# A change to a kernel

A Trainium2 kernel in raw Bass. Each change is traced through the code before it is run; then its result is given, and at the end why.

## The inputs

From the reference program:

~~~python
kernel_name = 'mk_adaln_d4_jaxref_r8_23a7aa'
~~~

The reference program's inputs, by name, type and shape:

~~~text
L0_attn_x: float32 [16, 256, 128]
L0_attn_wqkv: float32 [3072, 128]
L0_attn_wo: float32 [128, 1024]
L0_attn_q_norm_w: float32 [64]
L0_attn_k_norm_w: float32 [64]
L0_ffn_Wg: float32 [8, 128]
L0_ffn_W1: float32 [8, 256, 128]
L0_ffn_b1: float32 [8, 256]
L0_ffn_W2: float32 [8, 256, 128]
L0_ffn_b2: float32 [8, 256]
L0_ffn_W3: float32 [8, 128, 256]
L0_ffn_b3: float32 [8, 128]
L0_c: float32 [16, 128]
L0_wmod: float32 [128, 768]
L1_attn_emb_weight: float32 [32, 16]
L1_attn_qkv_w: float32 [3072, 128]
L1_attn_o_w: float32 [128, 1024]
L1_ffn_Wq: float32 [128, 128]
L1_ffn_bq: float32 [128]
L1_ffn_Wk: float32 [128, 128]
L1_ffn_bk: float32 [128]
L1_ffn_Wv: float32 [128, 128]
L1_ffn_bv: float32 [128]
L1_ffn_Wo: float32 [128, 128]
L1_ffn_bo: float32 [128]
L1_ffn_gW: float32 [128, 8]
L1_ffn_gb: float32 [8]
L1_ffn_W1: float32 [8, 128, 256]
L1_ffn_b1: float32 [8, 256]
L1_ffn_W2: float32 [8, 256, 128]
L1_ffn_b2: float32 [8, 128]
L1_ffn_ln1_g: float32 [128]
L1_ffn_ln1_b: float32 [128]
L1_ffn_ln2_g: float32 [128]
L1_ffn_ln2_b: float32 [128]
L1_c: float32 [16, 128]
L1_wmod: float32 [128, 768]
L2_attn_qw: float16 [128, 128]
L2_attn_kw: float16 [128, 128]
L2_attn_vw: float16 [128, 128]
L2_attn_ow: float16 [128, 128]
L2_ffn_gate_w: float32 [16, 128]
L2_ffn_gate_b: float32 [16]
L2_ffn_We1: float32 [16, 128, 64]
L2_ffn_be1: float32 [16, 64]
L2_ffn_We2: float32 [16, 64, 128]
L2_ffn_be2: float32 [16, 128]
L2_ffn_We3: float32 [16, 128, 64]
L2_ffn_be3: float32 [16, 64]
L2_ffn_ws1: float32 [128, 128]
L2_ffn_bs1: float32 [128]
L2_ffn_ws2: float32 [128, 128]
L2_ffn_bs2: float32 [128]
L2_ffn_ws3: float32 [128, 128]
L2_ffn_bs3: float32 [128]
L2_c: float32 [16, 128]
L2_wmod: float32 [128, 768]
L3_attn_W_qkv: float32 [128, 384]
L3_attn_b_qkv: float32 [384]
L3_attn_W_out: float32 [128, 128]
L3_attn_b_out: float32 [128]
L3_ffn_W_r: float32 [128, 128]
L3_ffn_W_k: float32 [128, 128]
L3_ffn_W_v: float32 [128, 128]
L3_ffn_mu_r: float32 [128]
L3_ffn_mu_k: float32 [128]
L3_c: float32 [16, 128]
L3_wmod: float32 [128, 768]
~~~

## The kernel

This version passes the check below. Parts that the changes do not touch are left out, as marked.

~~~python
import numpy as np
import concourse.bass as bass
from concourse import mybir
from contextlib import ExitStack
from itertools import cycle
from dataclasses import dataclass
from typing import Callable
F32 = mybir.dt.float32
F16 = mybir.dt.float16
BF16 = mybir.dt.bfloat16
ALU = mybir.AluOpType
ACT = mybir.ActivationFunctionType
# ... lines 13 to 16 left out
        self.sem, self.n = sem, 0
    def up(self):
        self.n += 1
        return 1
class Bank:
    def __init__(self, t, full, free):
        self.t, self.full, self.free, self.n = t, full, free, 0
# ... lines 24 to 28 left out
        self.t, self.full, self.free, self.n, self.before = t, full, free, n, n - 1
# ... lines 30 to 37 left out
class Guest:
    steps: int
    take: Callable
# ... lines 41 to 53 left out
def program(nc, dr, out, stages=STAGES):
    ctx = ExitStack()
    with ctx:
        sem = lambda n: ctx.enter_context(nc.semaphore(n))
        NB = 48960
        big = ctx.enter_context(nc.sbuf_tensor("big", [128, NB], F32))
        PALL = ctx.enter_context(nc.psum_tensor("pb", [128, 4096], F32))
        banks = [PALL[:, 512 * i:512 * i + 512] for i in range(8)]
        BK = [Bank(banks[i], sem(f"full{i}"), sem(f"free{i}")) for i in range(8)]
        top = [0]
        def place(n):
            top[0] = base + n
        def alloc(n):
            o = top[0]
            top[0] += n
            assert top[0] <= NB, top[0]
            return big[:, o:o + n]
# ... lines 71 to 74 left out
        mask16 = alloc(14 * 64).bitcast(F16)
        MASKS = mask16.bitcast(BF16).rearrange("p (k c) -> p k c", k=14)
# ... lines 77 to 82 stand in the diff
        MODS = [alloc(4 * 16).rearrange("p (k b) -> p k b", k=4) for _ in range(2)]
        GA = alloc(16 * 256).rearrange("p (b k) -> p b k", b=16)
        st = alloc(8 * 6).rearrange("p (k s) -> p k s", k=8)
# ... lines 86 to 88 left out
        HT = [alloc(512) for _ in range(2)]
# ... lines 90 to 96 left out
        base = top[0]
        raw_at = base + 6144
        GT = EPS[:, 32:48]
        passing = big[:, base + 12288:base + 13328]
# ... lines 101 to 107 left out
        ld_wa, ld_wf, ld_wm, ld_wi, ld_tri = (sem(f"ld_{n}") for n in ("wa", "wf", "wm", "wi", "tri"))
# ... lines 109 to 120 left out
        def act(e, o, i, f, bias=0.0, scale=1.0):
            return e.activation(o, i, f, bias=bias, scale=scale)
# ... lines 123 to 147 left out
        class Norm:
            def __init__(self, own_v, own_g, mod, which, slots, r0, two_slots=False, tiles=None, same_order=False):
                self.ready = (lambda c: 4 * c + 4) if same_order else (lambda c: max(self.tiles(c)) + 1)
                self.tiles = tiles or (lambda c: range(4 * c, 4 * c + 4))
                self.ov, self.og, self.mod, self.which, self.slots, self.r0 = own_v, own_g, mod, which, slots, r0
                self.c0 = chunks[0]
                chunks[0] += 8
                self.two = two_slots
                self.last = norms[-1] if norms else None
# ... lines 157 to 165 left out
            def rstd(self, e, c):
                e.wait_ge(mean_made, self.c0 + c + 1)
                rstd_gpsimd(e, self.og, 4, self.slot(c), rstd_made)
            def normed(self, e, c, i0=0, i1=4, half=None):
                if i0 == 0 and not half:
                    e.wait_ge(rstd_made, self.c0 + c + 1)
# ... lines 172 to 182 left out
            def turn(self, e, c):
                s = self.slots["ln", c]
                e.wait_ge(normed_made, self.c0 + c + 1)
# ... lines 186 to 214 left out
        def start_up():
            def sync(e):
                e.dma_start(CT, dr["c0"]).then_inc(ld_wm, 16)
                e.dma_start(WM, dr["wmod0"]).then_inc(ld_wm, 16)
# ... lines 219 to 236 left out
        class Modulation:
# ... lines 238 to 240 left out
            def tensor(self, e, ug, uc):
                e.wait_ge(ld_wm, 32 * (self.k + 1))
# ... lines 243 to 253 left out
            def scalar(self, e):
                e.wait_ge(ld_wm, 32 * (self.k + 1))
                act(e, self.sc, CT, ACT.Silu).then_inc(silu_made, 1)
# ... lines 257 to 287 left out
        class Opening:
            def __init__(self):
                self.m = Modulation(0, big[:, base:base + 16], TMPS, big[:, base + 16:base + 272])
# ... lines 291 to 316 left out
        pair_scored, pair_maxed, pair_exped, pair_turned = (sem(f"pair_{n}") for n in ("scored", "maxed", "exped", "turned"))
        even_out, odd_out, pair_valued = sem("even_out"), sem("odd_out"), sem("pair_valued")
        chunk_out, chunk_scaled = sem("chunk_out"), sem("chunk_scaled")
        recip_made, st_recip, ld_recip = sem("recip_made"), sem("st_recip"), sem("ld_recip")
        wides = [0]
        def wide_attention(layer, opening=None):
            causal = layer == 0
            top[0] = base
            own_v, own_g = Own(sem(f"wide_v{layer}")), Own(sem(f"wide_g{layer}"))
            Wv = WA[:, 0:3072]
            WO = WA[:, 3072:4096].rearrange("p (j c) -> p j c", j=8)
            QKV = [alloc(6144) for _ in range(2)]
            Qb = [a[:, 0:2048].rearrange("p (j t) -> p j t", j=8) for a in QKV]
            KT = [a[:, 2048:4096].rearrange("p (j t) -> p j t", j=8) for a in QKV]
# ... lines 331 to 337 stand in the diff
            SM = [alloc(32) for _ in range(2)]
            RC = alloc(32)
            RT = alloc(128)
            if causal:
                SQ = [WI[:, 0:512], alloc(512)]
                QR = [WF[:, 512 * i:512 * i + 512] for i in range(12)]
                T2 = [alloc(512) for _ in range(4)]
                HALF = alloc(32)
                TAB = WI[:, 512:1024].rearrange("p (k t d) -> p k t d", k=4, t=2)
                SS = [alloc(64) for _ in range(3)]
                MX = [alloc(4) for _ in range(2)]
            else:
                U = WF[:, 0:16 * 384].rearrange("p (h m) -> p h m", h=16)
                raw = big[:, raw_at:raw_at + 6144]
            p0, r0, b0, c0 = 128 * wides[0], residuals[0], 16 * wides[0], 64 * wides[0]
            wides[0] += 1
            residuals[0] += 32
            ring = BK[5:8]
# ... lines 356 to 370 stand in the diff
                    return (a + 1) // 2
                return a // 2 + 1 if 2 * (ahead - 1) <= a < 14 and a % 2 == 0 else None
# ... lines 373 to 379 stand in the diff
                        step(-1, a, a - ahead + 1, u)
            def take_tick(t, a, b, u, ring=ring):
                if 0 <= a < 16:
                    take("project", a, u, ring=ring)
                if causal and 0 <= b < 16:
                    take("turn", b, u, ring=ring)
# ... lines 386 to 393 stand in the diff
                if turned_in(a, u) is not None:
                    take("ln", turned_in(a, u), ring=ring)
            norm = Norm(own_v, own_g, MODS[layer % 2], 0, slots, r0)
# ... lines 397 to 415 left out
            def v_writable(e, b):
                if b >= 2:
                    e.wait_ge(pair_valued, p0 + 8 * (b - 1))
            def block(n):
                return n // 4, (n // 2) % 2, n % 2
            def tensor_project(e, a, u):
# ... lines 422 to 426 left out
                s = slots["project", a, u]
# ... lines 428 to 435 left out
            def tensor_turn(e, b, n):
                if not causal or not 0 <= b < 16:
                    return
                s = slots["turn", b, n]
# ... lines 440 to 447 left out
            def tensor_sums(e, t):
                for step, c in posts(t):
                    if step == "turn":
                        s = slots[step, c]
# ... lines 452 to 459 stand in the diff
                        s = slots[step, c]
                        e.wait_ge(chunk_scaled, c0 + 4 * c + 4)
                        bk = fill(e, s)
                        for j in range(8):
                            x = mm(e, bk[:, 0:128], OT[(4 * c + j // 2) % 6][:, j % 2, 128 * qt:128 * qt + 128], WO[:, j, :],
                                   j == 0, j == 7)
                        x.then_inc(s.full, 1)
                if turned_in(a, u) is not None:
                    norm.turn(e, turned_in(a, u))
            def tensor_v(e, b, n):
                tile, half = n // 2, n % 2
                s = slots["v", b, n]
                bk = fill(e, s)
                mm(e, bk[:, :], h_of(b)[:, 128 * tile:128 * tile + 128], Wv[:, 2048 + 512 * half:2560 + 512 * half],
                   True, True).then_inc(s.full, 1)
# ... lines 475 to 481 stand in the diff
                    e.wait_ge(even_out, p0 + p - 1)
                    e.wait_ge(odd_out, p0 + p - 1)
                bank = [banks[2 * (p % 2) + i] for i in range(2)]
# ... lines 485 to 491 left out
                for qt in range(2):
                    w = 128 if causal and qt == 0 else 256
                    at = 0 if qt == 0 else width - 256
                    for i in range(2):
                        rows = slice(64 * i, 64 * i + 64)
                        t = mm(e, bank[i][:, at:at + w], Qb[b % 2][rows, j, 128 * qt:128 * qt + 128], KT[b % 2][rows, j, 0:w],
                               not causal, True)
                t.then_inc(pair_scored, 1)
            def turn(e, p):
                e.wait_ge(pair_exped, p0 + p + 1)
                for i in range(2):
                    for blk in range(width // 128):
                        at = width // 128 * i + (blk if causal else 2 * (blk % 2) + blk // 2)
                        for half in range(2):
                            rows = slice(64 * half, 64 * half + 64)
                            t = e.transpose(banks[2 * (p % 2) + half][:, 64 * at:64 * at + 64],
                                            PS[p % 2][rows, i, 128 * blk:128 * blk + 128], IDF[rows, rows])
# ... lines 509 to 518 stand in the diff
                    e.wait_ge(chunk_out, c0 + c)
                o = banks[4]
                for kb in range(2):
# ... lines 522 to 528 stand in the diff
                tensor_turn(e, b, u)
                tensor_extra(e, t, a, b, u)
            def tensor_hosted(e, i):
                if i == 0:
                    e.wait_ge(ld_wa, 16 * (layer + 1))
                hosted_step(i, lambda *at: tensor_prepare(e, *at))
            def tensor(e):
                if causal:
                    e.wait_ge(ld_small, 16)
                    begun(lambda *at: tensor_prepare(e, *at), stop=0)
                    e.wait_ge(ld_wq, 16)
                    begun(lambda *at: tensor_prepare(e, *at), 0, 1)
                    opening.tensor_table(e)
                    e.wait_ge(ld_wa, 16 * (layer + 1))
                    begun(lambda *at: tensor_prepare(e, *at), 1)
# ... lines 544 to 553 left out
                for t in range(last):
# ... lines 555 to 558 left out
                    tensor_extra(e, t, a, b, u)
                    if t < 128:
# ... lines 561 to 567 stand in the diff
            h3 = lambda a: a.rearrange("p (h d) -> p h d", h=8)
            def vector_project(e, a, u):
                if not 0 <= a < 16:
                    return
                s = slots["project", a, u]
                if causal:
                    N = 8 * a + u
                    qk, tile, half = block(u)
                    if N >= 12:
                        v = slots["turn", (N - 12) // 8, (N - 12) % 8]
# ... lines 578 to 589 left out
            def vector_squares(e, a, u):
                if not causal or not 0 <= a < 16:
                    return
                s = slots["project", a, u]
# ... lines 594 to 597 left out
            def vector_spread(e, t):
                for step, c in posts(t):
                    if step == "turn":
                        s = slots["turn", c]
                        bk = empty(e, s)
                        if c:
                            e.wait_ge(st_recip, 16 * (b0 + c))
                        e.tensor_copy(RT[0:32, :], bk[0:32, 0:128]).then_inc(s.free, 1)
            def vector_sums(e, t):
                for step, c in posts(t):
                    if step == "recip":
                        e.wait_ge(pair_exped, p0 + 8 * c + 8)
                        if c:
                            s = slots["turn", c - 1]
                            e.wait_ge(s.full, s.n)
                        e.reciprocal(RC, SM[c % 2]).then_inc(recip_made, 1)
            def vector_extra(e, t, a, b, u):
                for step, c in posts(t):
                    if step in ("c0", "c1"):
                        qt = 2 * c + int(step[1])
                        s = slots[step, c]
                        bk = empty(e, s)
# ... lines 620 to 627 stand in the diff
                        norm.stats(e, c)
                    elif u in (3, 4):
                        norm.normed(e, c, 2 * u - 6, 2 * u - 4)
            def vector_v(e, b, n):
                tile, half = n // 2, n % 2
                s = slots["v", b, n]
                bk = empty(e, s)
                v_writable(e, b)
                e.tensor_copy(VB[b % 2][:, tile, 8 * half:8 * half + 8, :],
                              bk[:, :].rearrange("p (h d) -> p h d", h=8)).then_inc(s.free, 1)
            def rowmax(e, p):
                s, nm, mx = p % 2, NM[p % 2], MX[p % 2]
# ... lines 640 to 646 left out
                e.tensor_reduce(mx[:, 2:4], two[:, :, 128:384], AXX, ALU.max, negate=True).then_inc(own_v.sem, own_v.up())
                e.wait_ge(own_v.sem, own_v.n)
                e.tensor_tensor(nm.rearrange("p (t i) -> p t i", t=2), mx.rearrange("p (t i) -> p t i", t=2), rstd_q(p // 8)[:, :, 2 * (p % 8):2 * (p % 8) + 2],
                                ALU.mult).then_inc(pair_maxed, 1)
            def rstd_q(b):
                return SS[b % 3][:, 0:32].rearrange("p (t h) -> p t h", t=2)
            def biased_rowmax(e, p):
                j, nm, ps = p % 8, NM[p % 2], PS[p % 2]
# ... lines 655 to 657 left out
                for i in range(2):
                    for qt in range(2):
# ... lines 660 to 672 stand in the diff
                vector_squares(e, a, u)
            def vector_begun(e):
                behind = []
                def step(t, a, b, u):
# ... lines 677 to 680 left out
                    for at in behind:
                        vector_squares(e, *at)
                    behind[:] = [(a, u)]
                begun(step, 0)
                for at in behind:
                    vector_squares(e, *at)
            def vector(e):
                if causal:
                    e.memset(HALF, -0.5).then_inc(own_v.sem, own_v.up())
# ... lines 690 to 697 left out
                    t.then_inc(own_v.sem, own_v.up())
                    e.wait_ge(own_v.sem, own_v.n)
                    e.tensor_scalar(TAB[:, 0:2, :, :], TAB[:, 0:2, :, :], 0.125, None, ALU.mult).then_inc(own_v.sem, own_v.up())
                    norm.normed(e, 0)
                    e.wait_ge(own_v.sem, own_v.n)
# ... lines 703 to 707 left out
                for t in range(last):
# ... lines 709 to 720 left out
                        e.wait_ge(pair_turned, p0 + t)
                        e.tensor_copy(*turned_out(t - 1, 0)).then_inc(even_out, 1)
# ... lines 723 to 728 stand in the diff
                bk = empty(e, s)
                v_writable(e, b)
                act(e, VB[b % 2][:, tile, 8 * half:8 * half + 8, :], bk[:, :].rearrange("p (h d) -> p h d", h=8),
                    ACT.Copy).then_inc(s.free, 1)
            def scalar_project(e, a, u):
                if not 0 <= a < 16:
                    return
                s = slots["project", a, u]
# ... lines 737 to 742 left out
                elif u % 2 == 0:
                    bk = empty(e, s)
                    qk_writable(e, a)
                    act(e, Qb[a % 2][:, u, :], bk[:, 0:256], ACT.Copy, scale=0.125)
                    act(e, KT[a % 2][:, u, :], bk[:, 256:512], ACT.Copy).then_inc(s.free, 1)
            def scalar_turn(e, b, u):
                if causal and 0 <= b < 16:
                    qk, tile, half = block(u)
                    s = slots["turn", b, u]
                    bk = empty(e, s)
                    qk_writable(e, b)
# ... lines 754 to 761 stand in the diff
                        s = slots["v", 2 * c - 3, 3]
                        e.wait_ge(s.full, s.n)
                    elif c == 0 and hosted:
                        start.ht_free(e)
# ... lines 766 to 785 stand in the diff
                scalar_project(e, a, u)
                scalar_extra(e, a, b, u)
            def scalar(e):
                if causal:
                    begun(lambda *at: scalar_prepare(e, *at))
# ... lines 791 to 795 left out
                for t in range(last):
# ... lines 797 to 806 left out
                    if 0 <= t - 2 < 128 and t % 2 == 1:
                        c = (t - 2) // 2
                        e.wait_ge(pair_valued, p0 + t - 1)
                        if c >= 6:
                            v = slots["c1", (c - 6) // 4]
                            e.wait_ge(v.full, v.n)
                        act(e, OT[c % 6], banks[4].rearrange("p (j t) -> p j t", j=2), ACT.Copy).then_inc(chunk_out, 1)
# ... lines 814 to 821 left out
            def gpsimd_rstd(e, b, qk):
                half = SS[b % 3][:, 32 * qk:32 * qk + 32]
                e.wait_ge(ssq_made, 8 * b + 4 * qk + 4)
                e.tensor_scalar(half, half, 1.0 / 64, 1e-6, ALU.mult, ALU.add).then_inc(own_g.sem, own_g.up())
# ... lines 826 to 831 stand in the diff
                    if 2 <= u < 6:
                        n = u + 2
# ... lines 834 to 840 left out
                    if u == 6:
                        gpsimd_rstd(e, a, 0)
# ... lines 843 to 856 stand in the diff
                        residual_gpsimd(e, r0 + qt, qt)
            def gpsimd(e):
                if causal:
                    begun(lambda *at: gpsimd_tick(e, *at))
                for t in range(last):
                    gpsimd_tick(e, t, t // 8 + ahead, t // 8 + 1, t % 8)
                    if 0 <= t - guests_at < guest.steps:
                        guest.gpsimd(e, t - guests_at)
            def sync(e):
# ... lines 866 to 873 stand in the diff
                    if b0 + b >= 2:
                        e.wait_ge(ld_recip, 32 * (b0 + b - 1))
                    e.dma_start(dr["recip"][b % 2], RT[0:32, :]).then_inc(st_recip, 16)
                    e.wait_ge(st_recip, 16 * (b0 + b + 1))
                    if b:
                        e.wait_ge(chunk_scaled, c0 + 4 * b)
                    for i in range(2):
                        src = bass.AP(dr["recip"].tensor, (b % 2) * 4096 + 256 * i, [[0, 64], [512, 8], [1, 256]])
                        e.dma_start(R[64 * i:64 * i + 64, :, :], src).then_inc(ld_recip, 16)
                    if b == 14:
                        if causal:
                            s = slots["turn", 15, 7]
# ... lines 886 to 888 left out
            def tail_sync(e):
                s = slots["c1", 15]
                e.wait_ge(s.full, s.n)
            start = Guest(8, lambda i: hosted_step(i, lambda *at: take_tick(*at, ring=BK[6:8])),
                          tensor_hosted,
# ... lines 894 to 900 stand in the diff
                         lambda e, i: None,
                         lambda e, i: gpsimd_tick(e, 128 + left[i], 16, 17, left[i]), tail_sync)
            _, guest = yield start, tail
# ... lines 904 to 907 left out
            guest.mem_free = lambda e: e.wait_ge(pair_valued, p0 + 120)
# ... lines 909 to 912 left out
            for t in range(last):
                take_tick(t, t // 8 + ahead, t // 8 + 1, t % 8)
                if 0 <= t - guests_at < guest.steps:
                    guest.take(t - guests_at)
# ... lines 917 to 925 left out
        def keep_top2(e, own, src, n, E, tri, dst, w1, w2):
# ... lines 927 to 933 left out
            at = own.n
            e.tensor_tensor(a, other, mine, ALU.is_gt).then_inc(own.sem, own.up())
            e.wait_ge(own.sem, at)
# ... lines 937 to 958 left out
        def moe(k, E, X1=None):
# ... lines 960 to 962 left out
            some = lambda n: [alloc(512) for _ in range(n)]
# ... lines 964 to 1007 left out
            R = 17 if pairs else E
            nunit = 9 if pairs else E
            nf = 1 if pairs else 2
            T = 8 * nunit
            c0 = moe_chunks[0]
# ... lines 1013 to 1019 left out
            def take(ring, *key):
                r = rings[ring]
                slots[key] = r[taken[ring] % len(r)].use()
                taken[ring] += 1
            if k == 0:
                pieces = ["stats", "normed", "turn", "logits", "gate", "spread", "seed"]
                at = {p: i + 1 for i, p in enumerate(pieces)}
            elif k == 1:
                pieces = ["x1", "logits", "gate", "spread", "seed"]
                at = dict(zip(pieces, (0, 1, 3, 6, 7)))
            else:
                pieces = ["stats", "normed", "turn", "logits", "gate", "groups", "top_a", "top_b"]
                at = dict(zip(pieces, (0, 1, 3, 4, 5, 6, 7, 8)))
# ... lines 1033 to 1041 left out
            def steps(t):
                c, u = t // nunit, t % nunit
                found = [(c + ahead, p) for p in pieces if at[p] == u and c + ahead < 8]
                if pairs and t >= 9 and u == 2 and c + ahead - 1 < 8:
                    found = [(c + ahead - 1, "spread")] + found
# ... lines 1047 to 1069 left out
            def tensor_piece(e, c, p):
# ... lines 1071 to 1087 left out
                elif p == "spread":
                    u = slots["spread", c]
                    e.wait_ge(combined, c0 + c + 1)
# ... lines 1091 to 1172 left out
            def vector_gate(e, c):
                glv, gpv, gkv, cm = v3(gl), v3(gp), v3(gk), v3(CMB[c % nr])
                w1, w2 = works(c)
                if k == 0:
                    keep_top2(e, own, glv, 4, E, TRI8, gkv, w1, w2)
                    e.wait_ge(exp_made, c0 + c + 1)
# ... lines 1179 to 1186 left out
                e.wait_ge(exp_made, c0 + c + 1)
# ... lines 1188 to 1213 left out
            def vector_groups(e, c):
# ... lines 1215 to 1219 left out
                kb = kg.unsqueeze(2).to_broadcast([128, 16, 4])
                gf = gl.rearrange("p (g a) -> p g a", g=16)
                e.tensor_tensor(gf, gf, kb, ALU.mult).then_inc(own.sem, own.up())
# ... lines 1223 to 1225 left out
                e.tensor_tensor(gf, gf, kb, ALU.add).then_inc(own.sem, own.up())
# ... lines 1227 to 1296 left out
            def vector_down(e, t):
                c, u = t // nunit, t % nunit
                s = c % nr
                if pairs:
                    if u == 8:
                        e.wait_ge(summed, 9 * c + 9)
                        for i in range(4):
                            n = r0 + 4 * c + i
                            residual_vector(e, n, tiles(c)[i], banks[4 + c % 2][:, 128 * i:128 * i + 128], 128).then_inc(gated, 1)
# ... lines 1306 to 1374 left out
            def scalar_piece(e, c, p):
# ... lines 1376 to 1389 left out
                elif p == "gate":
                    e.wait_ge(shifted, c0 + c + 1)
                    act(e, gp[:, 0:4 * E], gp[:, 0:4 * E], ACT.Exp).then_inc(exp_made, 1)
# ... lines 1393 to 1548 left out
        MX = [alloc(24) for _ in range(2)]
# ... lines 1550 to 1577 left out
        class Parts:
            def __init__(self, own, p0, pairs, wait_qk):
                self.own, self.p0, self.pairs, self.wait_qk, self.b0 = own, p0, pairs, wait_qk, split_n[0]
                split_n[0] += 16
            def gpsimd(self, e, b):
                i, own = b % 2, self.own
                self.wait_qk(e, b)
                if self.b0 + b >= 2:
                    e.wait_ge(parts_sent[i], 16 * COPIES_OUT * ((self.b0 + b) // 2))
                e.tensor_copy(PARTS[i][:, 0, :], QKB[i]).then_inc(part1, 1)
                e.wait_ge(part1, self.b0 + b + 1)
                if self.b0 + b:
                    e.wait_ge(part3, self.b0 + b)
# ... lines 1591 to 1593 left out
                e.wait_ge(part2, self.b0 + b + 1)
# ... lines 1595 to 1650 left out
        def narrow_attention(k):
# ... lines 1652 to 1671 left out
            width = 384 if causal else 512
# ... lines 1673 to 1687 left out
            ring = BK[5:8]
# ... lines 1689 to 1691 left out
            last = 128 + 9
            guests_at = 126 if k == 1 else 98
            def steps(t):
                b, i = t // 8 + 2, t % 8
                c = (b + 2 - b % 2) // 2
                found = []
# ... lines 1698 to 1713 left out
            def posts(t):
                return [(step, (t - late) // 8) for step, late in (("back0", 17), ("back1", 17), ("a", 19), ("c", 21), ("z", 22), ("d", 24))
                        if t >= late and (t - late) % 8 == 0 and (t - late) // 8 < 16]
            def neg(t):
                return [(t - 7) // 4] if t >= 7 and (t - 7) % 4 == 0 and (t - 7) // 4 < 32 else []
            def take(*key, ring=ring):
                slots[key] = ring[taken[0] % len(ring)].use()
                taken[0] += 1
# ... lines 1722 to 1761 left out
            def scores_t(e, p):
# ... lines 1763 to 1781 left out
                for kb in range(2):
                    q0 = 128 if causal and kb else 0
# ... lines 1784 to 1788 left out
            def value(e, g):
                b = g // 4
                if g % 4 == 0:
                    s = slots["v", b]
                    e.wait_ge(s.free, s.n)
                if g % 2 == 0 and g >= 2:
                    e.wait_ge(o_out, o0 + g // 2)
                e.wait_ge(exped, p0 + 2 * g + 2)
                o = banks[4]
                for kb in range(2):
                    q0 = 128 if causal and kb else 0
                    for c in range(4):
                        u = 4 * g + c
                        v = 144 * kb + 9 * (u % 16)
                        t = mm(e, o[32 * c:32 * c + 32, 256 * (g % 2) + q0:256 * (g % 2) + 256], VR[b % 4][:, v:v + 32],
                               PT[(2 * g + c // 2) % 4][:, c % 2, 256 * kb:256 * kb + 256 - q0], kb == 0, kb == 1)
                t.then_inc(valued, 1)
# ... lines 1806 to 1884 left out
            def vector_piece(e, b, p):
# ... lines 1886 to 1895 left out
                elif p in ("qk0", "qk1"):
# ... lines 1897 to 1905 left out
                    if b >= 2 and not qk:
                        e.wait_ge(part3, parts.b0 + b - 1)
# ... lines 1908 to 1985 left out
            def scalar_piece(e, b, p):
# ... lines 1987 to 1994 left out
                elif p == "qk0" and not causal:
                    s = slots[p, b]
                    bk = empty(e, s)
                    if b >= 2:
                        e.wait_ge(part3, parts.b0 + b - 1)
# ... lines 2000 to 2014 left out
            def scalar(e):
                for t in range(last):
                    p = t - lag
                    if 0 <= p < 128:
# ... lines 2019 to 2022 left out
                        act(e, PT[p % 4][:, :, 0:width], two[:, :, 0:width], ACT.Exp).then_inc(exped, 1)
                    for g in value_at(t):
                        if g % 2 == 1:
# ... lines 2026 to 2030 left out
                            act(e, OV[b % 2][:, (g // 2) % 2, :], banks[4], ACT.Copy).then_inc(o_out, 1)
# ... lines 2032 to 2037 left out
                    for step, b in posts(t):
# ... lines 2039 to 2080 left out
            def gpsimd(e):
                e.wait_ge(pads_made, k)
                for t in range(last):
# ... lines 2084 to 2087 left out
                    for step, b in posts(t):
# ... lines 2089 to 2097 left out
            def sync(e):
                if k == 2:
                    tail.sync(e)
                    e.dma_start(CT, dr["c3"]).then_inc(ld_wm, 16)
                    e.dma_start(WM, dr["wmod3"]).then_inc(ld_wm, 16)
# ... lines 2103 to 2105 left out
                for b in range(2, 16):
                    parts.out(e, b)
# ... lines 2108 to 2113 stand in the diff
                        e.wait_ge(gated, 32 * k)
                        second_gates(e, k)
# ... lines 2116 to 2125 left out
            own_end = Guest(4, lambda i: [take(step, b, ring=BK[6:8]) for step, b in own_tail(i) if step not in "zd"],
# ... lines 2127 to 2134 left out
            for t in range(last):
                for h in neg(t):
                    take("neg", h)
                for step, b in posts(t):
                    if step not in "zd":
                        take(step, b)
                for b, piece in steps(t):
                    take_piece(b, piece)
                if tail_at(t) >= 0:
                    tail.take(tail_at(t))
                if 0 <= t - guests_at < guest.steps:
                    guest.take(t - guests_at)
            yield Stage(tensor, vector, scalar, gpsimd, sync)
        def layer3_attention():
# ... lines 2149 to 2153 left out
            OV = [alloc(512) for _ in range(2)]
# ... lines 2155 to 2158 left out
            lag, last, guests_at = 4, 64 + 9, 42
# ... lines 2160 to 2163 left out
            ring = [BK[6], BK[7], BK[5]]
# ... lines 2165 to 2167 left out
            def steps(t):
                found = [] if t < 0 else [(t // 4 + ahead, p) for at, p, ahead in ((0, "qk", 3), (1, "split", 3), (2, "v", 2))
                         if at == t % 4 and t // 4 + ahead < 16]
                found += [(4 + (t - first) // 4, p) for first, p in ((2, "stats"), (3, "normed"), (5, "ln"))
                          if t >= first and (t - first) % 4 == 0 and (t - first) // 4 < 4]
                return found
            def hosted_step(i):
                found = [(c, p) for c in range(4) for p, at in (("stats", 0), ("normed", 1), ("ln", 3)) if 2 * c + at == i]
                return found + {10: [(0, "qk"), (0, "split")], 11: [(0, "v")], 12: [(1, "qk"), (1, "split")], 13: [(1, "v")],
                                14: [(2, "qk"), (2, "split")]}.get(i, [])
            def posts(t):
                return [(step, (t - late) // 2) for step, late in (("back", 7), ("a", 8), ("c", 9))
                        if t >= late and (t - late) % 2 == 0 and (t - late) // 2 < 32]
            def neg(t):
                return [(t - 3) // 2] if t >= 3 and t % 2 == 1 and (t - 3) // 2 < 32 else []
            def take(*key, ring=ring):
                slots[key] = ring[taken[0] % len(ring)].use()
                taken[0] += 1
            def y_at(t):
                return [(t - 42) // 6] if t >= 42 and (t - 42) % 6 == 0 and (t - 42) // 6 < 4 else []
            def tensor_piece(e, g, p):
                if p == "ln":
                    norm.turn(e, g)
# ... lines 2191 to 2239 left out
            def value(e, u):
                g, it, half = u // 4, u // 2, u % 2
                if u % 4 == 0:
                    s = slots["v", g]
                    e.wait_ge(s.free, s.n)
                if half == 0 and it >= 1:
                    e.wait_ge(o_out, o0 + it)
                e.wait_ge(exped, p0 + u + 1)
                o = banks[4]
                for i in range(2):
                    for j in range(4):
                        x = 128 * (2 * half + i)
                        v = 144 * (it % 2) + 9 * (2 * (4 * half + j) + i)
                        t = mm(e, o[32 * j:32 * j + 32, x:x + 128], VR[g % 4][:, v:v + 32], PT[u % 4][:, i, 128 * j:128 * j + 128],
                               True, True)
                t.then_inc(valued, 1)
# ... lines 2256 to 2384 left out
            def scalar_piece(e, g, p):
# ... lines 2386 to 2391 left out
                if g >= 2:
                    e.wait_ge(part3, parts.b0 + g - 1)
# ... lines 2394 to 2400 left out
            def scalar(e):
                for t in range(last):
                    u = t - lag
                    if 0 <= u < 64:
# ... lines 2405 to 2407 left out
                        act(e, PT[u % 4], PALL[:, 1024:2048].rearrange("p (e x) -> p e x", e=2), ACT.Exp).then_inc(exped, 1)
# ... lines 2409 to 2414 left out
                    for u in values_at(t)[1:]:
# ... lines 2416 to 2420 left out
                        act(e, OV[it % 2], banks[4], ACT.Copy).then_inc(o_out, 1)
# ... lines 2422 to 2476 left out
            _, guest = yield start, own_end
# ... lines 2478 to 2505 left out
        def layer3_mix():
# ... lines 2507 to 2529 left out
            def take(c, p, bank):
                if p == "ln" and c == 4:
                    slots["half", c] = bank()
                if p in ("ln", "key", "gate", "val"):
                    slots[p, c] = bank()
# ... lines 2535 to 2588 left out
                        norm.modulated_tiles(e, c, lambda i: HP[c % 4][:, i, 1:129], 0, 2, "half")
# ... lines 2590 to 2657 left out
            def vector(e):
# ... lines 2659 to 2670 left out
                e.wait_ge(rstd_made, norm.c0 + 5)
# ... lines 2672 to 2687 left out
            def gpsimd(e):
                e.wait_ge(half_mean, 1)
                rstd_gpsimd(e, own_g, 2, norm.slot(4), half_rstd)
                e.wait_ge(mean_made, norm.c0 + 5)
# ... lines 2692 to 2698 left out
            ring = cycle(BK[0:5])
            start = Guest(30, lambda i: [take(c, p, start.bank) for c, p in hosted_step(i)],
                          tensor_hosted, vector_hosted, scalar_hosted, gpsimd_hosted, sync_hosted, vector_first=vector_hosted_first)
            tail, _ = yield start, None
# ... lines 2703 to 2708 left out
        def next_weights(e):
# ... lines 2710 to 2712 left out
            e.dma_start(CT, dr["c1"]).then_inc(ld_wm, 16)
            e.dma_start(WM, dr["wmod1"]).then_inc(ld_wm, 16)
# ... lines 2715 to 2727 left out
        def _(e):
# ... lines 2729 to 2731 left out
        def _(e):
# ... lines 2733 to 2735 left out
        def _(e):
# ... lines 2737 to 2739 left out
        def _(e):
# ... lines 2741 to 2743 left out
        def _(e):
# ... lines 2745 to 2749 left out
def constants():
# ... lines 2751 to 2756 left out
    big = np.float32(-1e30)
# ... lines 2758 to 2784 left out
    S = sin[:, ch].T * np.where(c8 % 2 == 0, -1.0, 1.0)[:, None]
# ... lines 2786 to 2795 left out
def layouts(I):
# ... lines 2797 to 2813 left out
    up = lambda w: w.transpose(2, 0, 1).reshape(128, -1)
    bias = lambda b: b.reshape(-1, 128).T
# ... lines 2816 to 2839 left out
def kernel(**inputs):
# ... lines 2841 to 2845 left out
    feed, dr = {}, {}
    for n, a in arrays.items():
        feed[f"in_{n}"] = np.ascontiguousarray(a)
        dr[n] = nc.dram_tensor(f"in_{n}", a.shape, mybir.dt.from_np(a.dtype), kind="ExternalInput").ap()
    dr["parts"] = nc.dram_tensor("parts", (4, 2, 128, 8, 256), BF16, kind="Internal").ap()
    dr["comb"] = nc.dram_tensor("comb", (3, 16, 512), F32, kind="Internal").ap()
    dr["gates"] = nc.dram_tensor("gates", (16, 256), F32, kind="Internal").ap()
    dr["recip"] = nc.dram_tensor("recip", (2, 32, 128), F32, kind="Internal").ap()
    dr["scratch"] = nc.dram_tensor("scratch", (16, 512), F32, kind="Internal").ap()
# ... lines 2855 to 2858 left out
~~~

## The check

Each version is built for the chip and then run in the instruction-level simulator with its race detector on. The run must end, and the outputs must be finite and agree with the reference within bounds. A version can fail by a data race, a semaphore race, a deadlock, NaN or inf, wrong values, a read of memory that it has not written, or a refusal by the build. The simulator fills memory that was never written with NaN and refuses most reads of bytes that still belong to an earlier tile.

## Change 1, to the kernel above

~~~diff
--- before.py
+++ after.py
@@ -77,6 +77,7 @@
         MKB, MKX = MASKS[:, 0, :], MASKS[:, 1, :]
         EPS = alloc(64)
         WA = alloc(4096)
+        spare_at = top[0] - 256
         WF = alloc(6400)
         WM = alloc(768)
         CT = alloc(16)
@@ -331,7 +332,7 @@
             VB = [a[:, 4096:6144].rearrange("p (t h d) -> p t h d", t=2, h=16) for a in QKV]
             PS = [alloc(1024).rearrange("p (e x) -> p e x", e=2) for _ in range(2)]
             width = 384 if causal else 512
-            TS = [alloc(2 * width) for _ in range(2)]
+            TS = [alloc(2 * width) for _ in range(2)] + [WM if causal else big[:, spare_at:spare_at + 1024]]
             OT = [alloc(512).rearrange("p (j t) -> p j t", j=2) for _ in range(6)]
             R = alloc(2048).rearrange("p (j t) -> p j t", j=8)
             NM = [alloc(4) for _ in range(2)]
@@ -356,15 +357,17 @@
             taken = [0]
             slots = {}
             hosted = not causal
-            last = 128 + 2
+            last = 128 + 3
             guests_at = 120 if causal else 112
             ahead = 2 if causal else 1
-            v_at = (2, 3, 4, 5)
+            def values_in(b, u):
+                found = (b - 1, 3) if u == 1 else (b, u // 2 - 1) if u in (3, 5, 7) else None
+                return [found] if found and 0 <= found[0] < 16 else []
             def take(*key, ring=ring):
                 slots[key] = ring[taken[0] % len(ring)].use()
                 taken[0] += 1
             def posts(t):
-                return [(step, t // 8 - 1) for step, late in (("recip", 0), ("turn", 1), ("scale0", 3), ("scale1", 4), ("c0", 6), ("c1", 7))
+                return [(step, t // 8 - 1) for step, late in (("recip", 0), ("turn", 2), ("scale0", 4), ("scale1", 5), ("c0", 6), ("c1", 7))
                         if t >= 8 and t % 8 == late]
             def normed_in(a):
                 if a == -1 or causal and a == 1:
@@ -373,7 +376,7 @@
             def turned_in(a, u):
                 if a == -1 or causal and a == 1:
                     return (a + 1) // 2 if u == 7 else None
-                return (a + 1) // 2 if a < 15 and a % 2 == 1 and u == 0 else None
+                return (a + 1) // 2 if a < 15 and a % 2 == 1 and u == 2 else None
             def begun(step, first=-1, stop=ahead):
                 for a in range(first, stop):
                     for u in range(8):
@@ -386,8 +389,8 @@
                 for step, c in posts(t):
                     if step == "turn":
                         take(step, c, ring=ring)
-                if 0 <= b < 16 and u in v_at:
-                    take("v", b, v_at.index(u), ring=ring)
+                for v in values_in(b, u):
+                    take("v", *v, ring=ring)
                 for step, c in posts(t):
                     if step in ("c0", "c1"):
                         take(step, c, ring=ring)
@@ -452,8 +455,8 @@
                         e.wait_ge(recip_made, b0 + c + 1)
                         e.transpose(fill(e, s)[0:32, 0:128], RC, IDF).then_inc(s.full, 1)
             def tensor_extra(e, t, a, b, u):
-                if 0 <= b < 16 and u in v_at:
-                    tensor_v(e, b, v_at.index(u))
+                for v in values_in(b, u):
+                    tensor_v(e, *v)
                 for step, c in posts(t):
                     if step in ("c0", "c1"):
                         qt = int(step[1])
@@ -475,7 +478,7 @@
             def scores(e, p):
                 b, j = p // 8, p % 8
                 if j == 0:
-                    for key in (("v", b, 2), ("v", b, 3)) + ((("turn", b, 7),) if causal else (("project", b, 6), ("project", b, 7))):
+                    for key in (("turn", b, 7),) if causal else (("project", b, 6), ("project", b, 7)):
                         s = slots[key]
                         e.wait_ge(s.free, s.n)
                 if p >= 2:
@@ -509,10 +512,14 @@
                 t.then_inc(pair_turned, 1)
             def turned_out(p, half):
                 n = width // 64
-                return (TS[p % 2].rearrange("p (n q) -> p n q", n=n)[:, :, 64 * half:64 * half + 64],
+                return (TS[p % 3].rearrange("p (n q) -> p n q", n=n)[:, :, 64 * half:64 * half + 64],
                         banks[2 * (p % 2) + half][:, 0:width].rearrange("p (n q) -> p n q", n=n))
             def value(e, p):
                 b, j, c = p // 8, p % 8, p // 2
+                if j == 0:
+                    for n in (2, 3):
+                        s = slots["v", b, n]
+                        e.wait_ge(s.free, s.n)
                 e.wait_ge(even_out, p0 + p + 1)
                 e.wait_ge(odd_out, p0 + p + 1)
                 if p % 2 == 0 and c >= 1:
@@ -522,7 +529,7 @@
                     q0 = 128 if causal and kb else 0
                     for i in range(2):
                         t = mm(e, o[64 * i:64 * i + 64, 256 * (p % 2) + q0:256 * (p % 2) + 256], VB[b % 2][:, kb, 2 * j + i, :],
-                               TS[p % 2][:, width * i + 256 * kb:width * i + 256 * kb + 256 - q0], kb == 0, kb == 1)
+                               TS[p % 3][:, width * i + 256 * kb:width * i + 256 * kb + 256 - q0], kb == 0, kb == 1)
                 t.then_inc(pair_valued, 1)
             def tensor_prepare(e, t, a, b, u):
                 tensor_project(e, a, u)
@@ -561,7 +568,8 @@
                         scores(e, t)
                     if 0 <= t - 1 < 128:
                         turn(e, t - 1)
-                    if 0 <= t - 2 < 128:
+                    if t >= 3 and t % 2:
+                        value(e, t - 3)
                         value(e, t - 2)
                     if 0 <= t - guests_at < guest.steps:
                         guest.tensor(e, t - guests_at)
@@ -620,8 +628,9 @@
                         if qt == 0:
                             e.wait_ge(ld_ga, 16 * (layer + 1))
                         residual_vector(e, r0 + qt, qt, bk[:, 0:128], 0).then_inc(s.free, 1)
-                if 0 <= b < 16 and u in v_at[0::2]:
-                    vector_v(e, b, v_at.index(u))
+                for v in values_in(b, u):
+                    if v[1] % 2 == 0:
+                        vector_v(e, *v)
                 c = normed_in(a)
                 if c is not None:
                     if u == 0:
@@ -660,13 +669,13 @@
                         x = slice(256 * qt, 256 * qt + 256)
                         t = e.tensor_tensor_reduce(ps[:, i, x], banks[2 * (p % 2) + i][:, x],
                                                    U[:, 2 * j + i, 128 - 128 * qt:384 - 128 * qt], 1.0, -3.0e38, ALU.add, ALU.max,
-                                                   nm[:, 2 * qt + i:2 * qt + i + 1])
-                t.then_inc(own_v.sem, own_v.up())
-                e.wait_ge(own_v.sem, own_v.n)
-                e.tensor_scalar(nm, nm, -1.0, None, ALU.mult).then_inc(pair_maxed, 1)
+                                                   nm[:, 2 * i + qt:2 * i + qt + 1])
+                    t.then_inc(own_v.sem, own_v.up())
+                    e.wait_ge(own_v.sem, own_v.n)
+                    e.tensor_scalar(nm[:, 2 * i:2 * i + 2], nm[:, 2 * i:2 * i + 2], -1.0, None, ALU.mult).then_inc(pair_maxed, 1)
             def ts_writable(e, p):
-                if p >= 2:
-                    e.wait_ge(pair_valued, p0 + p - 1)
+                if p >= 3:
+                    e.wait_ge(pair_valued, p0 + p - 2)
             def vector_prepare(e, t, a, b, u):
                 vector_project(e, a, u)
                 vector_extra(e, t, a, b, u)
@@ -723,6 +732,7 @@
                     vector_squares(e, a, u)
                     if 0 <= t - guests_at < guest.steps:
                         guest.vector(e, t - guests_at)
+                e.wait_ge(pair_valued, p0 + 128)
             def scalar_v(e, b, n):
                 tile, half = n // 2, n % 2
                 s = slots["v", b, n]
@@ -754,8 +764,9 @@
                     act(e, (Qb, KT)[qk][b % 2][:, 4 * half:4 * half + 4, 128 * tile:128 * tile + 128],
                         bk[:, :].rearrange("p (j t) -> p j t", j=4), ACT.Copy).then_inc(s.free, 1)
             def scalar_extra(e, a, b, u):
-                if 0 <= b < 16 and u in v_at[1::2]:
-                    scalar_v(e, b, v_at.index(u))
+                for v in values_in(b, u):
+                    if v[1] % 2:
+                        scalar_v(e, *v)
                 c = turned_in(a, u)
                 if c is not None:
                     if c >= 2:
@@ -766,20 +777,21 @@
                     norm.modulated(e, c, lambda n: HT[c % 2][:, 256 * n:256 * n + 256])
             def exps(e, p):
                 s, b, j = p % 2, p // 8, p % 8
-                e.wait_ge(pair_maxed, p0 + p + 1)
+                e.wait_ge(pair_maxed, p0 + (p + 1 if causal else 2 * p + 1))
                 if p >= 2:
                     e.wait_ge(pair_turned, p0 + p - 1)
                 if j == 0 and b >= 2:
                     e.wait_ge(recip_made, b0 + b - 1)
-                for qt in range(2):
+                for n in range(4):
+                    qt, i = (n // 2, n % 2) if causal else (n % 2, n // 2)
                     at = 0 if qt == 0 else width - 256
                     w = 128 if causal and qt == 0 else 256
-                    for i in range(2):
-                        ps = PS[s][:, i, at:at + w]
-                        m, h = 2 * qt + i, 2 * j + i
-                        t = e.activation(ps, banks[2 * s + i][:, at:at + w] if causal else ps, ACT.Exp, bias=NM[s][:, m:m + 1],
-                                         scale=rstd_q(b)[:, qt, h:h + 1] if causal else 1.0,
-                                         accum_out=SM[b % 2][:, 2 * h + qt:2 * h + qt + 1])
+                    if n == 2 and not causal:
+                        e.wait_ge(pair_maxed, p0 + 2 * p + 2)
+                    ps, h = PS[s][:, i, at:at + w], 2 * j + i
+                    t = e.activation(ps, banks[2 * s + i][:, at:at + w] if causal else ps, ACT.Exp, bias=NM[s][:, n:n + 1],
+                                     scale=rstd_q(b)[:, qt, h:h + 1] if causal else 1.0,
+                                     accum_out=SM[b % 2][:, 2 * h + qt:2 * h + qt + 1])
                 t.then_inc(pair_exped, 1)
             def scalar_prepare(e, t, a, b, u):
                 scalar_turn(e, b, u)
@@ -826,6 +838,14 @@
                 e.wait_ge(own_g.sem, own_g.n)
                 e.tensor_tensor(half, half, HALF, ALU.pow).then_inc(rms_made, 1)
             def gpsimd_tick(e, t, a, b, u):
+                for step, c in posts(t):
+                    if step in ("scale0", "scale1"):
+                        half = int(step[5])
+                        e.wait_ge(ld_recip, 32 * (b0 + c + 1))
+                        for i in (2 * half, 2 * half + 1):
+                            k = 4 * c + i
+                            e.wait_ge(chunk_out, c0 + k + 1)
+                            e.tensor_tensor(OT[k % 6], OT[k % 6], R[:, 2 * i:2 * i + 2, :], ALU.mult).then_inc(chunk_scaled, 1)
                 if causal and 0 <= b < 16:
                     if u == 0:
                         gpsimd_rstd(e, b, 1)
@@ -843,14 +863,7 @@
                 if u == 1 and normed_in(a) is not None:
                     norm.rstd(e, normed_in(a))
                 for step, c in posts(t):
-                    if step in ("scale0", "scale1"):
-                        half = int(step[5])
-                        e.wait_ge(ld_recip, 32 * (b0 + c + 1))
-                        for i in (2 * half, 2 * half + 1):
-                            k = 4 * c + i
-                            e.wait_ge(chunk_out, c0 + k + 1)
-                            e.tensor_tensor(OT[k % 6], OT[k % 6], R[:, 2 * i:2 * i + 2, :], ALU.mult).then_inc(chunk_scaled, 1)
-                    elif step in ("c0", "c1"):
+                    if step in ("c0", "c1"):
                         qt = 2 * c + int(step[1])
                         s = slots[step, c]
                         e.wait_ge(s.free, s.n)
@@ -866,8 +879,6 @@
                 if not causal:
                     e.wait_ge(gated, 32)
                     second_gates(e, 1)
-                    e.dma_start(CT, dr["c2"]).then_inc(ld_wm, 16)
-                    e.dma_start(WM, dr["wmod2"]).then_inc(ld_wm, 16)
                 for b in range(16):
                     s = slots["turn", b]
                     e.wait_ge(s.free, s.n)
@@ -894,7 +905,7 @@
                           lambda e, i: hosted_step(i, lambda *at: vector_prepare(e, *at)),
                           lambda e, i: hosted_step(i, lambda *at: scalar_prepare(e, *at)),
                           lambda e, i: hosted_step(i, lambda *at: gpsimd_tick(e, *at)), nothing)
-            left = (3, 4, 6, 7)
+            left = (4, 5, 6, 7)
             tail = Guest(4, lambda i: take_tick(128 + left[i], 16, 17, left[i], ring=BK[6:8]),
                          lambda e, i: tensor_extra(e, 128 + left[i], 16, 17, left[i]),
                          lambda e, i: vector_extra(e, 128 + left[i], 16, 17, left[i]),
@@ -2108,6 +2119,8 @@
                     parts.back(e, b)
                     if k == 1 and b == 5:
                         tail.sync(e)
+                        e.dma_start(CT, dr["c2"]).then_inc(ld_wm, 16)
+                        e.dma_start(WM, dr["wmod2"]).then_inc(ld_wm, 16)
                         e.dma_start(WA[:, 0:384].bitcast(F16), dr["wa2"]).then_inc(ld_wa, 16)
                         e.dma_start(WA[:, 1152:2176], dr["rope8"]).then_inc(ld_wa, 16)
                     if k == 2 and b == 5:
~~~

### Trace

1. The hunks in order.
- `spare_at = top[0] - 256`, placed between `WA = alloc(4096)` and `WF = alloc(6400)`.
- `TS` gains a third buffer: `WM` when causal, else `big[:, spare_at:spare_at + 1024]`.
- `last` becomes 131. `values_in` replaces `v_at`. `posts` moves turn/scale0/scale1 to 2/4/5. `turned_in` moves to u == 2.
- take, tensor, vector and scalar users of the v slots follow `values_in`.
- `scores` loses the v waits; `value` gains them at j == 0.
- `turned_out` and `value` use `TS[p % 3]`; values run in pairs on odd t.
- `biased_rowmax` posts `pair_maxed` twice per pair; `ts_writable` moves to p - 2; `exps` is reordered.
- Vector gets a final wait on `pair_valued`.
- Gpsimd scaling moves to the front of its tick.
- The c2/wmod2 loads move to the narrow stage k == 1, b == 5. `left` becomes (4, 5, 6, 7).

2. V slots. With b = t//8 + 1, block b's halves 0, 1, 2 go at t = 8b-5, 8b-3, 8b-1 and half 3 at 8b+1. Block 0: `begun` covers u = 3, 5, 7 with b = 0, and t = 1 (b = 1, u = 1) gives (0, 3). Block 15: half 3 comes at t = 121 with b = 16, accepted because found[0] is 15. `value(8b)` runs at t = 8b+3, where `("v", b, 2)` and `("v", b, 3)` are waited for and already issued. Half 1 is evacuated by scalar and half 0 by vector. Half 3's ring slot and wait both exist before use. Every v has one producer and one evacuator, by parity of the half. This closes.

3. Paired values. At t = 3 `value(0)`, `value(1)` follow scores(3) and turn(2). Their copies are issued by t = 2. At t = 129, values 126 and 127 run; t = 130 is the last tick and posts "turn" for c = 15. Scalar's chunk copy at odd t waits `pair_valued` >= p0+t-1: at t = 3 it wants 2, at t = 129 it wants 128. Both counts are reached. `value(2)` at t = 5 wants chunk_out 1, made at t = 3. No cycle appears.

4. `TS` reuse. Copy p goes to slot p % 3, whose last reader is value(p-3); `pair_valued` >= p0+p-2 means pairs 0 to p-3 are done. Copy 3 at t = 4 wants count 1, given at t = 3. Copy 4 wants 2, also t = 3. Copy 125 wants 123, where value(122) is issued at t = 125. This closes for both engines if scalar calls the same function; its call is in left-out lines.

5. `pair_maxed` and NM. Causal posts one per pair, non-causal two. With p0 = 128 for the second wide layer, exps waits 128+2p+1, then 128+2p+2 before n == 2. `nm[:, 2 * i + qt]` matches n = 2i + qt in exps; causal keeps 2*qt + i. Indices agree.

6. Scaling and tail. Turn for block c is at t = 8c+10, scales at 8c+12 and 8c+13, c0 at 8c+14. c0 waits `chunk_scaled` 4c+4. For c = 15, ticks 132 to 135 are the four `left` values, and turn at 130 is inside the main loop. OT: chunk 6 at t = 15 waits c1 of block 0, which tensor fills at t = 15 ahead of its values. This closes.

7. The third buffer when causal is `WM`, 768 columns = 2 * 384, so the shape fits. The wmod1 load sits in `next_weights`, whose waits are left out; nothing is concluded there.

8. The third buffer when not causal: what lies at `spare_at`? After `WA = alloc(4096)`, top[0] is the end of WA, so `spare_at` is WA column 3840. The slice of 1024 columns covers WA[3840:4096] and then WF[0:768]. Is either part free in that layer? `WO = WA[:, 3072:4096].rearrange("p (j c) -> p j c", j=8)` puts j = 6 at 3840:3968 and j = 7 at 3968:4096. `U = WF[:, 0:16 * 384]` puts heads 0 and 1 at WF[0:768]. Both are live. The unused tail WF[6144:6400] plus the 768 columns of WM would also add up to 1024, but they are not where this offset points.

9. Is the overwritten data read afterwards? Pair 2's copies at t = 3 fill TS[2] with transposed exponentials: 512 columns per head of the pair, so WO j = 6, 7 and both U heads are replaced. At p = 8, `biased_rowmax` uses `U[:, 2 * j + i, ...]` with j = 0, that is heads 0 and 1. At t = 14, c0 of block 0 multiplies by `WO[:, j, :]` for all j. The ld_wa load for the layer is waited for before use, and no printed line reloads either region between blocks. So from block 1 heads 0 and 1 carry probabilities in place of the bias, and every output projection from block 0 on uses wrong weights for j = 6 and 7.

10. Would the race detector object first? U: writes at p = 5 precede rowmax(8), because that needs scores(8), which waits `even_out` and `odd_out` >= p0+7, so copies 0 to 6 are complete. The next write, p = 8, needs turn(8), which needs exps(8), which needs `pair_maxed` for both heads of 8. The first write, p = 2, likewise follows rowmax(0).

11. WO: c0 at t = 14 follows scores(13), which waited for copies 0 to 11; c1 at t = 15 follows scores(14), copies 0 to 12. The next write to the slot, p = 14, waits `pair_turned` from turn(14), issued at t = 15 after tensor_extra. The Trainium skill's TensorE page states that matmuls start and complete in program order, so turn(14)'s increment follows those reads. Pair 17 is later still. Every printed overlap is ordered, so no race is shown.

12. Loads of the next weights: `tail_sync` waits for c1 of block 15 to be full, which follows all pairs. The lines that refill WF are left out, so a race there is possible but not shown.

13. Could NaN appear? Exponentials are taken after subtracting a maximum of the same biased scores (`ps` is both reduced and exponentiated), so the stored values are at most about 1 and finite. As bias or weights they keep sums finite, and the bytes are written. The result is finite.

14. Weighing: the misplaced `spare_at` makes the non-causal third `TS` buffer overwrite live WO columns and live bias heads, with ordered accesses on every schedule. The other hunks close or rest on left-out waits. The forecast is finite wrong outputs; a race with an unseen WF reload is the second possibility.

Verdict before the run: it gives wrong values (chance of passing: 3 in 100).

### Result

The version failed with a data race.

~~~text
RaceCondition: Single-core race (core 0)
READ(big) without proper synchronization with prior op WRITE(big) which is Activation instruction #1331, but this READ is only synchronized with Activation instructions through #1329.
Prior Instruction I-39305 : ACT Activation wait:S[pair_turned]>=149 out=[dt.float32@big_set+9216:[[48960, 128], [128, 8], [1, 64]]] in=[dt.float32@pb_set+512:[[4096, 128], [1, 512]], 0, 1, 0] func=ActivationFunctionType.Copy  update:S[odd_out]++1
Current Instruction I-8991 :  PE Matmult out=[dt.float32@pb_set+3072:[[4096, 128], [1, 128]]] in=[dt.float32@big_set+9152:[[48960, 128], [1, 128]], dt.float32@big_set+41090:[[48960, 128], [1, 128]]] start_tensor_calc=False stop_tensor_calc=False tile_size=(128, 128) tile_position=(0, 0) 
~~~

## Trying a fix

Step 8 located this. The ACT write at 9216 is half 1 of pair 20 in `TS[2]`, based at 9152; the PE read at 9152 is `WO` j = 6. `spare_at` was recorded one allocation early; after `WF`, the same expression gives the free 256 plus `WM`'s 768 columns.

~~~diff
--- before.py
+++ after.py
@@ -78,6 +78,6 @@
         EPS = alloc(64)
         WA = alloc(4096)
+        WF = alloc(6400)
         spare_at = top[0] - 256
-        WF = alloc(6400)
         WM = alloc(768)
         CT = alloc(16)
~~~

The slice now covers `WF[:, 6144:6400]` and all of `WM`, exactly 1024 columns. It ends where `CT` begins and misses `WO` and `U`. The c2/wmod2 loads already come later, in the narrow stage, so they leave `WM` alone here. The remaining risk is a left-out load of `WF` or a left-out user of `WM`; vector's final wait and the tail's wait likely cover those. Chance of passing: 90 in 100.

The patched version passed the check.

The run confirms that the moved line ends the race; the patched version was not run on a chip. The patch cures the fault: the buffer shares no bytes with `WO` or `U`, and no order is added. It gives up nothing of the change. Setting `spare_at = top[0] - 1024` after `WM = alloc(768)` would give the same place. No run tested the moved c2/wmod2 loads alone.

## Why change 1 failed

A buffer may share bytes with other data only where that data is no longer needed when it is overwritten, and where waits or explicit drains order each engine's write against the other engines' reads of the same bytes. The message shows the second condition broken, and the code shows the first broken too. The Trainium skill's overview states that engines run in parallel and are ordered only by semaphores. Before the change both `TS` buffers had their own `alloc(2 * width)`, apart from `WA` and `WF`. A chip would be harmed: by the code, probabilities replace output weights and bias under any timing.

The trace in hindsight. Step 8 found the overlap, but step 11 closed the race wrongly: "Every printed overlap is ordered, so no race is shown." It tested block 0 alone, where c0 and c1 (t = 14, 15) fall between slot writes 11 and 14, and dismissed the rest with "Pair 17 is later still." Eight pairs per block against three slots shifts the phase. At t = 22, c0 of block 1 is issued ahead of scores(22); scores(21) waited for `odd_out` >= p0 + 20, so copies 0 to 19, and copy 20 uses slot 2. Carrying step 11 on to block 1 shows it.

Step 10 has the same gap for `U`: at p = 24, scores(24) waits for copies 0 to 22, while the scalar copy of pair 23 writes slot 2; that race is likely, and no run showed it. Step 9's wrong values follow from the code, but the race stopped the run first. Step 14's "with ordered accesses on every schedule" repeats the error of step 11, and its fallback, a race with a WF reload, named another pair.

To carry over. When a rotating buffer is found to overlap live data, check its order against the readers over a full common period of the two counts (here 3 slots and 8 pairs per block) before ruling out a race in favour of wrong values.
